# Attention phase: softmax denominator partial sums regrouped, one addition moved to an accumulating DMA, denominator matmuls and weight-quantisation steps rescheduled

A Trainium2 kernel in raw Bass, reviewed for correctness before it was run.

## The reference

~~~python
import numpy as np
import jax
import jax.numpy as jnp
def _softmax(x, axis=-1):
    return jax.nn.softmax(x, axis=axis)
def _gelu(x):
    return jax.nn.gelu(x, approximate=True)
def _silu(x):
    return jax.nn.silu(x)
def _sigmoid(x):
    return jax.nn.sigmoid(x)
def _layernorm(x, axis=-1, eps=1e-05):
    m = jnp.mean(x, axis=axis, keepdims=True)
    v = jnp.var(x, axis=axis, keepdims=True)
    return (x - m) / jnp.sqrt(v + eps)
def _scatter_add(tgt, idx, src, axis=0):
    return tgt.at[idx].add(src)
def _segment_sum(src, seg, n):
    return jax.ops.segment_sum(src, seg, n)
kernel_name = 'mk_seq_preln_d1_jaxref_r2_9c740d'
def setup_inputs(seed: int=0):
    np.random.seed(seed)
    _w = jnp.asarray
    def _L0_attn_setup():
        import jax, jax.numpy as jnp
        import numpy as np
        D_MODEL, N_HEADS = (512, 16)
        D_H = D_MODEL // N_HEADS
        D_HR = D_H // 2
        D_LATENT = 128
        THETA = 10000.0
        def rope(x, theta=THETA):
            S, d = (x.shape[-2], x.shape[-1])
            inv = theta ** (-jnp.arange(0, d, 2, dtype=jnp.float32) / d)
            ang = jnp.arange(S, dtype=jnp.float32)[:, None] * inv
            cos, sin = (jnp.cos(ang), jnp.sin(ang))
            x1, x2 = (x[..., 0::2], x[..., 1::2])
            r1 = x1 * cos - x2 * sin
            r2 = x1 * sin + x2 * cos
            return jnp.stack([r1, r2], axis=-1).reshape(x.shape)
        key = jax.random.key(seed)
        ks = jax.random.split(key, 9)
        s = lambda fan_in: 1.0 / np.sqrt(fan_in)
        return {'x': jax.random.normal(ks[0], (4, 1024, D_MODEL), jnp.float32), 'W_DQ': jax.random.normal(ks[1], (D_MODEL, D_LATENT), jnp.float32) * s(D_MODEL), 'W_UQ': jax.random.normal(ks[2], (D_LATENT, N_HEADS * D_H), jnp.float32) * s(D_LATENT), 'W_QR': jax.random.normal(ks[3], (D_LATENT, N_HEADS * D_HR), jnp.float32) * s(D_LATENT), 'W_DKV': jax.random.normal(ks[4], (D_MODEL, D_LATENT), jnp.float32) * s(D_MODEL), 'W_UK': jax.random.normal(ks[5], (D_LATENT, N_HEADS * D_H), jnp.float32) * s(D_LATENT), 'W_UV': jax.random.normal(ks[6], (D_LATENT, N_HEADS * D_H), jnp.float32) * s(D_LATENT), 'W_KR': jax.random.normal(ks[7], (D_MODEL, D_HR), jnp.float32) * s(D_MODEL), 'W_O': jax.random.normal(ks[8], (N_HEADS * D_H, D_MODEL), jnp.float32) * s(N_HEADS * D_H)}
    _L0_attn_in = _L0_attn_setup()
    def _L0_ffn_setup():
        import jax, jax.numpy as jnp
        import numpy as np
        BLOCK = 16
        _GRID = jnp.array([0.0, 0.5, 1.0, 1.5, 2.0, 3.0, 4.0, 6.0], dtype=jnp.float32)
        _MID = jnp.array([0.25, 0.75, 1.25, 1.75, 2.5, 3.5, 5.0], dtype=jnp.float32)
        def fp4_quant_dequant(x):
            shape = x.shape
            xb = x.reshape(shape[:-1] + (shape[-1] // BLOCK, BLOCK))
            scale = jnp.max(jnp.abs(xb), axis=-1, keepdims=True) / 6.0
            scale = jnp.maximum(scale, jnp.float32(1e-12))
            xn = xb / scale
            idx = jnp.searchsorted(_MID, jnp.abs(xn))
            q = _GRID[idx] * jnp.sign(xn) * scale
            return q.reshape(shape)
        def fp4_linear(x, w):
            xq = fp4_quant_dequant(x)
            wq = fp4_quant_dequant(w)
            return jnp.einsum('bsk,nk->bsn', xq, wq)
        key = jax.random.key(seed)
        k1, k2, k3, k4 = jax.random.split(key, 4)
        H, I = (512, 1408)
        x = jax.random.normal(k1, (4, 2048, H), dtype=jnp.float32)
        w_gate = jax.random.normal(k2, (I, H), dtype=jnp.float32) * 0.02
        w_up = jax.random.normal(k3, (I, H), dtype=jnp.float32) * 0.02
        w_down = jax.random.normal(k4, (H, I), dtype=jnp.float32) * 0.02
        return {'x': x, 'w_gate': w_gate, 'w_up': w_up, 'w_down': w_down}
    _L0_ffn_in = _L0_ffn_setup()
    _d = {'L0_attn_x': _L0_attn_in['x'], 'L0_attn_W_DQ': _L0_attn_in['W_DQ'], 'L0_attn_W_UQ': _L0_attn_in['W_UQ'], 'L0_attn_W_QR': _L0_attn_in['W_QR'], 'L0_attn_W_DKV': _L0_attn_in['W_DKV'], 'L0_attn_W_UK': _L0_attn_in['W_UK'], 'L0_attn_W_UV': _L0_attn_in['W_UV'], 'L0_attn_W_KR': _L0_attn_in['W_KR'], 'L0_attn_W_O': _L0_attn_in['W_O'], 'L0_ffn_w_gate': _L0_ffn_in['w_gate'], 'L0_ffn_w_up': _L0_ffn_in['w_up'], 'L0_ffn_w_down': _L0_ffn_in['w_down']}
    _x0 = _d['L0_attn_x']
    _d['L0_attn_x'] = jax.random.normal(jax.random.fold_in(jax.random.key(seed), 1), (8, 1024, 512), dtype=_x0.dtype)
    del _x0
    return _d
def reference(L0_attn_x, L0_attn_W_DQ, L0_attn_W_UQ, L0_attn_W_QR, L0_attn_W_DKV, L0_attn_W_UK, L0_attn_W_UV, L0_attn_W_KR, L0_attn_W_O, L0_ffn_w_gate, L0_ffn_w_up, L0_ffn_w_down):
    def _L0_attn_ref(x, W_DQ, W_UQ, W_QR, W_DKV, W_UK, W_UV, W_KR, W_O):
        import jax, jax.numpy as jnp
        import numpy as np
        D_MODEL, N_HEADS = (512, 16)
        D_H = D_MODEL // N_HEADS
        D_HR = D_H // 2
        D_LATENT = 128
        THETA = 10000.0
        def rope(x, theta=THETA):
            S, d = (x.shape[-2], x.shape[-1])
            inv = theta ** (-jnp.arange(0, d, 2, dtype=jnp.float32) / d)
            ang = jnp.arange(S, dtype=jnp.float32)[:, None] * inv
            cos, sin = (jnp.cos(ang), jnp.sin(ang))
            x1, x2 = (x[..., 0::2], x[..., 1::2])
            r1 = x1 * cos - x2 * sin
            r2 = x1 * sin + x2 * cos
            return jnp.stack([r1, r2], axis=-1).reshape(x.shape)
        B, S, _ = x.shape
        d_qk = D_H + D_HR
        c_q = x @ W_DQ
        Qc = (c_q @ W_UQ).reshape(B, S, N_HEADS, D_H).transpose(0, 2, 1, 3)
        Qr = (c_q @ W_QR).reshape(B, S, N_HEADS, D_HR).transpose(0, 2, 1, 3)
        Qr = rope(Qr)
        c_kv = x @ W_DKV
        Kc = (c_kv @ W_UK).reshape(B, S, N_HEADS, D_H).transpose(0, 2, 1, 3)
        Kr = rope((x @ W_KR)[:, None, :, :])
        Kr = jnp.broadcast_to(Kr, (B, N_HEADS, S, D_HR))
        V = (c_kv @ W_UV).reshape(B, S, N_HEADS, D_H).transpose(0, 2, 1, 3)
        Q = jnp.concatenate([Qc, Qr], axis=-1)
        K = jnp.concatenate([Kc, Kr], axis=-1)
        scores = jnp.einsum('bhqd,bhkd->bhqk', Q, K)
        scores = jnp.clip(scores, -80.0, 80.0)
        causal = jnp.tril(jnp.ones((S, S), dtype=bool))
        scores = jnp.where(causal, scores, -jnp.inf)
        weights = jax.nn.softmax(scores / jnp.sqrt(jnp.float32(d_qk)), axis=-1)
        attn = jnp.einsum('bhqk,bhkd->bhqd', weights, V)
        attn = attn.transpose(0, 2, 1, 3).reshape(B, S, N_HEADS * D_H)
        return attn @ W_O
    def _L0_ffn_ref(x, w_gate, w_up, w_down):
        import jax, jax.numpy as jnp
        import numpy as np
        BLOCK = 16
        _GRID = jnp.array([0.0, 0.5, 1.0, 1.5, 2.0, 3.0, 4.0, 6.0], dtype=jnp.float32)
        _MID = jnp.array([0.25, 0.75, 1.25, 1.75, 2.5, 3.5, 5.0], dtype=jnp.float32)
        def fp4_quant_dequant(x):
            shape = x.shape
            xb = x.reshape(shape[:-1] + (shape[-1] // BLOCK, BLOCK))
            scale = jnp.max(jnp.abs(xb), axis=-1, keepdims=True) / 6.0
            scale = jnp.maximum(scale, jnp.float32(1e-12))
            xn = xb / scale
            idx = jnp.searchsorted(_MID, jnp.abs(xn))
            q = _GRID[idx] * jnp.sign(xn) * scale
            return q.reshape(shape)
        def fp4_linear(x, w):
            xq = fp4_quant_dequant(x)
            wq = fp4_quant_dequant(w)
            return jnp.einsum('bsk,nk->bsn', xq, wq)
        gate = fp4_linear(x, w_gate)
        y = fp4_linear(x, w_up)
        h = jax.nn.silu(gate) * y
        return fp4_linear(h, w_down)
    x = L0_attn_x
    x = x + _L0_attn_ref(_layernorm(x, axis=-1), L0_attn_W_DQ, L0_attn_W_UQ, L0_attn_W_QR, L0_attn_W_DKV, L0_attn_W_UK, L0_attn_W_UV, L0_attn_W_KR, L0_attn_W_O)
    x = x + _L0_ffn_ref(_layernorm(x, axis=-1), L0_ffn_w_gate, L0_ffn_w_up, L0_ffn_w_down)
    return x
_drawn_inputs = setup_inputs
def setup_inputs(seed=0):
    import zlib
    import numpy as np
    out = dict(_drawn_inputs(seed))
    spreads = {}
    factors = {}
    for name, (base, spread) in spreads.items():
        noise = np.random.default_rng([zlib.crc32(name.encode()), seed]).standard_normal(out[name].shape)
        drawn = base * np.exp(spread * noise) if base else spread * noise
        out[name] = jnp.asarray(drawn.astype(out[name].dtype))
    for name, factor in factors.items():
        out[name] = (out[name] * factor).astype(out[name].dtype)
    return out
~~~

## The kernel before

This version passed the check below.

Parts that the change does not touch are left out, as marked.

~~~python
from contextlib import ExitStack
import numpy as np
import concourse.bass as bass
from concourse import mybir
F32 = mybir.dt.float32
F32R = mybir.dt.float32r
I32 = mybir.dt.int32
U8 = mybir.dt.uint8
ALU = mybir.AluOpType
ACT = mybir.ActivationFunctionType
AX_X = mybir.AxisListType.X
P = 128
BANK = 512
S = 1024
D = 512
HEADS, DH, DR = 16, 32, 16
LAT = 128
DC = D // P
NI = 4
GROUPS = HEADS // NI
F = 1408
FC = F // P
QB = 16
LN_EPS = 1e-5
CLIP = 80.0
SCALE = 1.0 / float(np.sqrt(np.float32(DH + DR)))
P_MAX = float(np.exp(CLIP * SCALE))
P_MIN = float(np.exp(-CLIP * SCALE))
def rope_tables():
# ... lines 30 to 33 left out
    turn = np.tile(np.concatenate([-sin, sin]), (P // DR, 1))
    planes = [np.tile(-sin, (reps, 1)), np.tile(cos, (reps, 1)), np.tile(sin, (reps, 1)), turn]
# ... lines 36 to 38 left out
MAGIC = float(2 ** 22)
TIES = float(1.0 - 2.0 ** -23)
MIN_SCALE = float(np.float32(1e-12))
SIXTH = float(np.float32(1.0) / np.float32(6.0))
EXPONENT, TOP_MANTISSA = 0x7F800000, 0x00400000
SCALES_STEPS, ROUND_STEPS = 4, 3
def blocks_of(ap):
    return ap.rearrange("p (n e) -> p n e", e=QB)
def spread(scales, n):
    return scales.unsqueeze(2).to_broadcast([P, n, QB])
def fp4_scales(dve, x, amax, scale, inv, sem, base):
    dve.tensor_reduce(amax, blocks_of(x), AX_X, ALU.max, apply_absolute_value=True).then_inc(sem, 1)
    own(dve, sem, base + 1)
    dve.tensor_scalar(scale, amax, SIXTH * MAGIC, MIN_SCALE * MAGIC, ALU.mult, ALU.max).then_inc(sem, 1)
    own(dve, sem, base + 2)
    dve.reciprocal(inv, scale).then_inc(sem, 1)
    own(dve, sem, base + 3)
    dve.tensor_scalar(inv, inv, TIES, None, ALU.mult).then_inc(sem, 1)
CODE_ZERO = 64.0
CODE_STEP = float(2 ** 23)
CODES = 4
CONSTANT_BYTES = float(np.frombuffer(bytes([64] * CODES), np.float32)[0])
def fp4_half_scales(dve, x, amax, scale, inv, sem, base):
    dve.tensor_reduce(amax, blocks_of(x), AX_X, ALU.max, apply_absolute_value=True).then_inc(sem, 1)
    own(dve, sem, base + 1)
    dve.tensor_scalar(scale, amax, SIXTH / 2, MIN_SCALE / 2, ALU.mult, ALU.max).then_inc(sem, 1)
    own(dve, sem, base + 2)
    dve.reciprocal(inv, scale).then_inc(sem, 1)
    own(dve, sem, base + 3)
    dve.tensor_scalar(inv, inv, TIES / CODE_STEP, None, ALU.mult).then_inc(sem, 1)
def fp4_round(dve, y, big, tmp, sem, base):
    bits = big.bitcast(I32)
    dve.tensor_scalar(bits, bits, EXPONENT, TOP_MANTISSA, ALU.bitwise_and, ALU.bitwise_or).then_inc(sem, 1)
    own(dve, sem, base + 1)
    dve.scalar_tensor_tensor(out=tmp, in0=big, scalar=1.5, in1=y, op0=ALU.max, op1=ALU.add).then_inc(sem, 1)
    own(dve, sem, base + 2)
    dve.scalar_tensor_tensor(out=y, in0=big, scalar=1.5, in1=tmp, op0=ALU.max, op1=ALU.subtract,
                             reverse1=True).then_inc(sem, 1)
RING1 = 4
EDGE = 8
# ... lines 79 to 81 left out
FREED_BY_ACT = ["K0", "K1", "Q0", "Q1", "V0", "V1"]
FREED_BY_DVE = ["C0", "C1", "KR", "X0", "X1", "R"]
STORES1 = 14 * 16
class Front:
    def __init__(self, nc, ctx, t):
        def sb(name, shape, dt=F32):
            return ctx.enter_context(nc.sbuf_tensor("sb_" + name, shape, dt, side="right"))
        def sem(name):
            return ctx.enter_context(nc.semaphore(name))
# ... lines 91 to 97 left out
        WP = t["w_all"].shape[-1]
# ... lines 99 to 135 left out
def projections(nc, t, B, front):
    with ExitStack() as ctx:
        def sb(name, shape, dt=F32):
            return ctx.enter_context(nc.sbuf_tensor("sb_" + name, shape, dt))
        def sem(name):
            return ctx.enter_context(nc.semaphore(name))
        O_LAT, O_KR, O_UQ, O_UK, O_UV, O_QR = 0, 1024, 1536, 2048, 2560, 3072
        NW = O_QR + 256
        ring = [ctx.enter_context(nc.psum_tensor(f"p1_ring{i}", [P, 2, BANK], F32)) for i in range(RING1)]
# ... lines 145 to 169 left out
        WP = t["w_all"].shape[-1]
# ... lines 171 to 296 left out
        def _(pool):
# ... lines 298 to 300 left out
            def inverse_deviation(m):
# ... lines 302 to 305 left out
                own(pool, s_rstd, m * 2 + 2)
                pool.tensor_tensor(shift[:], negmean[:], rstd[:], ALU.mult).then_inc(s_rstd, 1)
            inverse_deviation(0)
            inverse_deviation(1)
# ... lines 310 to 314 left out
            def body(n, b, half, last):
                for k, name in enumerate(("KR", "R")):
# ... lines 317 to 322 left out
                    (freed_last if last else freed)(pool, n, name)
                    pool.tensor_tensor(a, a, b_, ALU.add).then_inc(rope_sum, 1)
                    pool.wait_ge(rope_hi, n * 2 + k + 1)
                    pool.tensor_tensor(lo, a, hi, ALU.subtract).then_inc(rope_lo, 1)
                    if name == "KR" and not is_last(b):
                        inverse_deviation(n + 2)
            blocks(pool, body)
        @block.scalar
        def _(act):
# ... lines 332 to 356 left out
            def body(n, b, half, last):
                units = units_of(last)
                act.wait_ge(stored[half], b * STORES1 + STORES1)
                for name in units:
                    number = unit(n, units.index(name))
                    ps = ring[slot(units, name)]
                    if name[0] == "C":
                        act.wait_ge(ps_ready, number + 1)
                        act.copy(c_hi[:, int(name[1])], ps[:, 0]).then_inc(act_hi, 1)
                    elif name[0] == "X":
                        round_x(int(name[1]), number, slot(units, name))
# ... lines 368 to 387 left out
        def _(dve):
# ... lines 389 to 392 left out
            def row_stats(m):
# ... lines 394 to 402 left out
                if not (isinstance(m, int) and m == 0):
                    dve.wait_ge(s_rstd, m * 2 + 1)
                dve.tensor_scalar(negmean[:], moments[:, :, 0], -1.0, None, ALU.mult).then_inc(s_stat, 1)
                dve.tensor_scalar(vareps[:], moments[:, :, 1], LN_EPS, None, ALU.add).then_inc(s_stat, 1)
            def rest_of_x(u, where, hi_count, free_count):
                dve.wait_ge(act_hi, hi_count)
# ... lines 409 to 419 left out
            dve.tensor_tensor(w_lo[:, 0:O_KR], w_raw[:, 0:O_KR], w_hi[:, 0:O_KR].bitcast(F32),
                              ALU.subtract).then_inc(s_wlo, 1)
            dve.wait_ge(s_w, 5 * 16)
            krw = w_raw[:, O_KR:O_UQ].rearrange("p (c n) -> p c n", c=DC)
# ... lines 424 to 433 left out
            dve.tensor_tensor(w_lo[:, O_KR:NW], w_raw[:, O_KR:NW], w_hi[:, O_KR:NW].bitcast(F32),
                              ALU.subtract).then_inc(s_wlo, 1)
            own(dve, s_wlo, 2)
            row_stats(1)
            y = blocks_of(piece_y[:])
            def quantise_first(n):
# ... lines 440 to 444 left out
                dve.tensor_tensor(y, blocks_of(piece_in[:]), spread(piece_inv[:], WP // QB),
                                  ALU.mult).then_inc(piece_ready, 1)
            def quantise_rest(n):
                own(dve, piece_ready, n + 1)
                dve.tensor_scalar(piece_big[:], piece_y[:], MAGIC, None, ALU.mult).then_inc(piece_magic, 1)
                own(dve, piece_magic, n + 1)
                fp4_round(dve, piece_y[:], piece_big[:], piece_tmp[:], piece_rounded, n * ROUND_STEPS)
                own(dve, piece_rounded, n * ROUND_STEPS + ROUND_STEPS)
                dve.tensor_tensor(y, y, spread(piece_scale[:], WP // QB), ALU.mult).then_inc(piece_done, 1)
            def body(n, b, half, last):
                units = units_of(last)
                his = [u for u in HI1 if u in units]
                for name in units:
# ... lines 458 to 461 left out
                    if name[0] == "C":
                        k = int(name[1])
                        dve.wait_ge(act_hi, hi_count)
                        dve.tensor_tensor(c_lo[:, k], ps[:, 0], c_hi[:, k].bitcast(F32),
                                          ALU.subtract).then_inc(dve_free, 1)
                    elif name == "KR":
                        pos = slice(half * BANK, (half + 1) * BANK)
# ... lines 469 to 471 left out
                        dve.tensor_tensor(turned_kr[:, 1, :], ps[32:32 + DR, 0, :], rope[32:32 + DR, 3, pos],
                                          ALU.mult).then_inc(dve_free, 1)
                    elif name == "R":
                        pos = slice(half * BANK, (half + 1) * BANK)
# ... lines 476 to 479 left out
                        dve.tensor_tensor(turned[:, 1], ps[:, 1, :].unsqueeze(1).to_broadcast([P, 2, BANK]),
                                          rope[:, 0:2, pos], ALU.mult).then_inc(dve_free, 1)
                        if not last:
                            quantise_rest(n)
# ... lines 484 to 495 left out
        def _(pe):
# ... lines 497 to 512 left out
            def body(n, b, half, last):
                units = units_of(last)
                for place, name in enumerate(units):
# ... lines 516 to 546 left out
                    else:
                        for s in range(2):
                            tok = slice((2 * int(name[1]) + s) * P, (2 * int(name[1]) + s + 1) * P)
                            i = three(ps[:, s, :], [((ckv[0][:, tok], ckv[1][:, tok]),
                                                     (w_hi[:, O_UV:O_QR], w_lo[:, O_UV:O_QR]))])
                    i.then_inc(ps_ready, 1)
            pe.wait_ge(s_wlo, 1)
            blocks(pe, body)
RING2 = 3
PROBS = 6
HALF = S // BANK
STEPS = [(half, j, max(0, P * (j - 4 * half))) for half in range(HALF) for j in range(4 * half + 4)]
NS = len(STEPS)
LOADS2 = 4 * 16
SUMS = [(4, 5), (6, 7)]
TOTAL_STEP = NS - 1
WARM_UP = 32
TOTAL = "total"
DENOMS = [0, 1, 2, 3, 8, 9, 10, 11, TOTAL]
DENOMS_AT = {3: [0], 4: [1], 5: [2], 6: [3], 9: [8], 11: [9]}
DENOMS_NEXT = [10, 11, TOTAL]
DENOMS_HALF = 4
DENOM_STEP = 6
LATE_SLOTS = 4
FIRST_LATE = 28
LATE = {28: 7, 29: 8, 30: 9, 31: 10, 32: 2, 33: 1}
def slot_of(n):
    return LATE[n] if n >= FIRST_LATE else n % PREP_SLOTS
def used_in(n):
    return sum(slot_of(m) == slot_of(n) for m in range(n))
CHUNK = 2 * NI * S // P
class Ahead:
    def __init__(self, nc, ctx, t):
        def sb(name, shape, dt=F32):
            return ctx.enter_context(nc.sbuf_tensor("sb_" + name, shape, dt))
        def sem(name):
            return ctx.enter_context(nc.semaphore(name))
# ... lines 584 to 596 left out
        self.ps_od = ctx.enter_context(nc.psum_tensor("ps_od", [P, 2, BANK], F32))
# ... lines 598 to 630 left out
    def divide_tile(self, pool, i, inverses, loads):
        pool.wait_ge(self.in_loaded[i], loads)
        pool.wait_ge(self.inv_loaded, inverses)
        at = self.at_in[:, i]
        pool.tensor_tensor(at, at, self.inv_in[:], ALU.mult).then_inc(self.at_divided, 1)
    def load_chunk(self, sp, a):
        sp.dma_start(self.chunk[:], self.dn[a]).then_inc(self.chunk_loaded, 16)
    def invert_chunk(self, dve):
        dve.reciprocal(self.chunk[:], self.chunk[:]).then_inc(self.chunk_inverted, 1)
    def store_chunk(self, sp, a):
# ... lines 641 to 644 left out
def attention(nc, t, B, front, ahead):
    with ExitStack() as ctx:
        def sb(name, shape, dt=F32):
            return ctx.enter_context(nc.sbuf_tensor("sb_" + name, shape, dt))
        def sem(name):
            return ctx.enter_context(nc.semaphore(name))
        scores = [ctx.enter_context(nc.psum_tensor(f"scores{i}", [P, 2, BANK], F32)) for i in range(RING2)]
# ... lines 652 to 666 left out
        WP = t["w_all"].shape[-1]
# ... lines 668 to 678 left out
        raw_split = sem("raw_split")
        loaded = front.loaded
        half_stored = STORES1 * (B + 1)
        sc_ready = sem("sc_ready")
        sc_free = sem("sc_free")
        clipped = sem("clipped")
        summed = sem("summed")
        pv_done = ahead.pv_done
        denoms_done = ahead.denoms_done
        o_free = sem("o_free")
        d_free = sem("d_free")
        total = sem("total")
        at_stored = [sem(f"at_stored{h}") for h in range(HALF)]
        d_stored = [sem(f"d_stored{h}") for h in range(HALF)]
        dn_v = t["dn"].rearrange("a p c -> (a p c)").rearrange("(g i q) -> g i q", i=NI, q=S)
        G2 = 2 * B
        def probs(k):
            k = k % PROBS
            return low_probs[:, k] if k < PROBS - 2 else high_probs[:, k - (PROBS - 2)]
        def groups(eng, body):
            body(0, 0, True, False)
            body(0, 1, False, False)
            if G2 > 2:
                with eng.Fori(1, G2 - 1, 1) as it2:
                    body(it2, 0, False, False)
                    body(it2, 1, False, False)
            body(G2 - 1, 0, False, False)
            body(G2 - 1, 1, False, True)
        def following(it2, s):
            return (it2, 1) if s == 0 else (it2 + 1, 0)
        def preceding(it2, s):
            return (it2, 0) if s == 1 else (it2 - 1, 1)
        def step_no(it2, s, k):
            return it2 * (2 * NS) + (s * NS + k)
        def half_no(it2, s, half):
            return it2 * 4 + (2 * s + half)
        def sums(it2, s, n):
            return it2 * (4 * len(SUMS)) + (s * len(SUMS) + n) * 2
        def denom_no(it2, s, n):
            return it2 * (2 * len(DENOMS)) + (s * len(DENOMS) + n)
        def totals(it2, s):
            return it2 * 4 + s * 2
        block = ctx.enter_context(nc.Block())
        @block.sync
        def _(sp):
            def load_raw(it2, s):
                g = it2 * 2 + s
                sp.wait_ge(raw_split, g * 2 + 2)
                front.load_raw(sp, g)
            def load(it2, s):
                g = it2 * 2 + s
# ... lines 730 to 735 left out
            def store_piece(it2):
                sp.wait_ge(w_done, it2 + 1)
                sp.dma_start(t["wq_all"][2 * B + it2], w_sb[:]).then_inc(w_stored, 16)
            def store(it2, s, half):
                sp.wait_ge(o_free, half_no(it2, s, half) + 2)
# ... lines 741 to 752 left out
            load(0, 1)
            def body(it2, s, first, last):
                if not first:
                    store(*preceding(it2, s), 1)
                    if not last:
                        sp.wait_ge(pv_done, step_no(it2, s, 0) + PROBS)
                        load(*following(it2, s))
                if s == 1 and not (isinstance(it2, int) and it2 == 0):
# ... lines 761 to 783 left out
                if s == 0:
                    if not (isinstance(it2, int) and it2 == G2 - 1):
                        sp.wait_ge(w_y, it2 + 1)
                        load_piece(it2 + 1)
                else:
                    store_piece(it2)
            groups(sp, body)
            sp.wait_ge(w_stored, 16 * (G2 + 1))
            for h in range(HALF):
                sp.wait_ge(at_stored[h], 16 * (2 * G2 + 1 - h))
                sp.wait_ge(d_stored[h], 16 * (2 * G2 + 1 - h))
            sp.wait_ge(ahead.chunk_stored, 16 * (G2 + 1))
        @block.gpsimd
        def _(pool):
            ahead.divide_tile(pool, 0, 16 * NI, 16)
        @block.scalar
        def _(act):
            act.sem_inc(sc_free, RING2)
            act.sem_inc(o_free, 1)
            act.sem_inc(d_free, 1)
            act.sem_inc(ahead.chunk_stored, 32)
            def round_raw(it2, s, k):
                act.wait_ge(raw_loaded, it2 * 64 + (s * 32 + 32))
                act.copy((k_hi, q_hi)[k][s][:], kq_raw[:, k]).then_inc(raw_rounded, 1)
            for h in range(HALF):
                act.sem_inc(at_stored[h], 16)
                act.sem_inc(d_stored[h], 16)
            act.sem_inc(w_stored, 16)
            def exponentials(it2, s, k, first, between=None):
                number = step_no(it2, s, k)
                off = STEPS[k][2]
                if first and PROBS - 2 <= k < PROBS:
                    act.wait_ge(front.stored[k - (PROBS - 2)], half_stored)
                act.wait_ge(pv_done, number + 1)
                if k >= PROBS and k - PROBS in DENOMS:
                    act.wait_ge(denoms_done, denom_no(it2, s, DENOMS.index(k - PROBS) + 1))
                if k < PROBS and k - PROBS + NS in DENOMS and not first:
                    act.wait_ge(denoms_done, denom_no(*preceding(it2, s), DENOMS.index(k - PROBS + NS) + 1))
                for n, x in enumerate(SUMS):
                    if k - PROBS in x:
                        act.wait_ge(summed, sums(it2, s, n + 1))
                    if k - PROBS + NS in x and not first:
                        act.wait_ge(summed, sums(*preceding(it2, s), n + 1))
                for pair in range(2):
                    act.wait_ge(sc_ready, number * 2 + (pair + 1))
                    act.activation(probs(k)[:, 2 * pair:2 * pair + 2, off:BANK],
                                   scores[(2 * k + pair) % RING2][:, :, off:BANK], ACT.Exp,
                                   scale=SCALE).then_inc(sc_free, 1)
                    if pair == 0 and between is not None:
                        copy_out(*between)
            def copy_denominators(it2, s, half):
                act.wait_ge(denoms_done, denom_no(it2, s, len(DENOMS) if half else DENOMS_HALF))
                act.wait_ge(d_stored[1 - half], it2 * 32 + (s * 16 + 16 + 16 * half))
                act.copy(d_sb[:], ps_d).then_inc(d_free, 1)
            def copy_out(it2, s, half):
                act.wait_ge(pv_done, step_no(it2, s, NS if half else 4) + PROBS)
                act.wait_ge(at_stored[half], it2 * 32 + (s * 16 + 16))
                act.copy(o_sb[:, half, :], ps_o).then_inc(o_free, 1)
            round_raw(0, 0, 0)
            round_raw(0, 0, 1)
            exponentials(0, 0, 0, True)
            def body(it2, s, first, last):
                for k in range(NS):
                    between = None
                    if k == 0 and not first:
                        between = (*preceding(it2, s), 1)
                    if k == 4:
                        between = (it2, s, 0)
                    if k + 1 < NS:
                        exponentials(it2, s, k + 1, first, between)
                    elif not last:
                        exponentials(*following(it2, s), 0, False)
                    if k == 0 and not first:
                        copy_denominators(*preceding(it2, s), 1)
                    if k == DENOM_STEP:
                        copy_denominators(it2, s, 0)
                    if k in (1, 2) and not last:
                        round_raw(*following(it2, s), k - 1)
                    if k == 2 and s == 1:
                        act.wait_ge(w_y, it2 + 1)
                        act.mul(w_big[:], w_sb[:], MAGIC).then_inc(w_magic, 1)
                    if last and 7 <= k < 7 + GROUPS:
                        if k == 7:
                            act.wait_ge(ahead.s_wo, 16)
                        act.copy(ahead.wo_hi[:, k - 7], ahead.x1[:, k - 7]).then_inc(ahead.s_wo_hi, 1)
# ... lines 869 to 873 left out
        def _(dve):
            dve.wait_ge(s_cst, 3)
            def clip(it2, s, k):
# ... lines 877 to 887 left out
                if off_rest < BANK:
                    pr = probs(k)[:, :, off_rest:BANK]
                    i = dve.tensor_scalar(pr, pr, P_MAX, P_MIN, ALU.min, ALU.max)
                i.then_inc(clipped, 1)
            def add_up(it2, s, n, pair, first):
                a, b = SUMS[n]
                own(dve, clipped, step_no(it2, s, b) + 1)
                if not first:
                    dve.wait_ge(denoms_done, denom_no(it2, s, 0))
                heads = slice(2 * pair, 2 * pair + 2)
                dve.tensor_tensor(added[:, n, heads], probs(a)[:, heads], probs(b)[:, heads],
                                  ALU.add).then_inc(summed, 1)
            def add_sums(it2, s, pair):
                own(dve, summed, sums(it2, s, 1) + (pair + 1))
                heads = slice(2 * pair, 2 * pair + 2)
                dve.tensor_tensor(added[:, 0, heads], added[:, 0, heads], added[:, 1, heads], ALU.add).then_inc(total, 1)
            def rest_of_raw(it2, s, k):
                dve.wait_ge(raw_rounded, it2 * 4 + (s * 2 + k + 1))
                dve.tensor_tensor((k_lo, q_lo)[k][s][:], kq_raw[:, k], (k_hi, q_hi)[k][s][:].bitcast(F32),
                                  ALU.subtract).then_inc(raw_split, 1)
            dve.sem_inc(raw_split, 2)
            rest_of_raw(0, 0, 0)
            rest_of_raw(0, 0, 1)
            clip(0, 0, 0)
            def rest_of_wo(c):
                dve.wait_ge(ahead.s_wo_hi, c + 1)
                dve.tensor_tensor(ahead.wo_lo[:, c], ahead.x1[:, c], ahead.wo_hi[:, c].bitcast(F32),
                                  ALU.subtract).then_inc(ahead.s_wo_lo, 1)
            def body(it2, s, first, last):
                scaled = it2 * SCALES_STEPS
# ... lines 918 to 920 left out
                for k in range(NS):
# ... lines 922 to 925 left out
                    if k == 0 and s == 0:
                        dve.wait_ge(w_loaded, it2 * 16 + 16)
                        dve.tensor_reduce(w_amax[:], blocks_of(w_in[:]), AX_X, ALU.max,
                                          apply_absolute_value=True).then_inc(w_scaled, 1)
                    elif k == 3 and s == 1:
                        if not last:
                            rest_of_raw(*following(it2, s), 0)
                        dve.wait_ge(w_magic, it2 + 1)
                        dve.tensor_scalar(w_bits, w_bits, EXPONENT, TOP_MANTISSA, ALU.bitwise_and,
                                          ALU.bitwise_or).then_inc(w_rounded, 1)
                    elif k == 1 and s == 0:
                        own(dve, w_scaled, scaled + 1)
                        dve.tensor_scalar(w_scale[:], w_amax[:], SIXTH * MAGIC, MIN_SCALE * MAGIC, ALU.mult,
                                          ALU.max).then_inc(w_scaled, 1)
                    elif k == 4 and s == 1:
                        if not last:
                            rest_of_raw(*following(it2, s), 1)
                        own(dve, w_rounded, rounded + 1)
                        dve.scalar_tensor_tensor(out=w_tmp[:], in0=w_big[:], scalar=1.5, in1=w_sb[:], op0=ALU.max,
                                                 op1=ALU.add).then_inc(w_rounded, 1)
                    elif k == 2 and s == 0:
                        own(dve, w_scaled, scaled + 2)
                        dve.reciprocal(w_inv[:], w_scale[:]).then_inc(w_scaled, 1)
                    elif k == 10 and s == 1:
                        add_sums(it2, s, 1)
                        own(dve, w_rounded, rounded + 2)
                        dve.scalar_tensor_tensor(out=w_sb[:], in0=w_big[:], scalar=1.5, in1=w_tmp[:], op0=ALU.max,
                                                 op1=ALU.subtract, reverse1=True).then_inc(w_rounded, 1)
                    elif k == 3:
                        if not last:
                            rest_of_raw(*following(it2, s), 0)
                        own(dve, w_scaled, scaled + 3)
                        dve.tensor_scalar(w_inv[:], w_inv[:], TIES, None, ALU.mult).then_inc(w_scaled, 1)
                    elif k == 4:
                        if not last:
                            rest_of_raw(*following(it2, s), 1)
                    elif k == 5:
                        add_up(it2, s, 0, 0, first)
                    elif k == 6:
                        add_up(it2, s, 0, 1, first)
                    elif k == 7:
                        add_up(it2, s, 1, 0, first)
                    elif k == 8:
                        add_up(it2, s, 1, 1, first)
                    elif k == 9:
                        add_sums(it2, s, 0)
                        if s == 1 and not (isinstance(it2, int) and it2 == 0):
                            dve.wait_ge(ahead.chunk_loaded, it2 * 16)
                            ahead.invert_chunk(dve)
                    elif k == 10:
                        add_sums(it2, s, 1)
                    elif k == 11 and s == 0:
                        own(dve, w_scaled, scaled + 4)
                        if first:
                            dve.wait_ge(front.piece_stored, 16 * (2 * B + 1))
                        dve.wait_ge(w_stored, it2 * 16 + 16)
                        dve.tensor_tensor(w, blocks_of(w_in[:]), spread(w_inv[:], WP // QB), ALU.mult).then_inc(w_y, 1)
                    elif k == 11:
                        own(dve, w_rounded, rounded + 3)
                        dve.tensor_tensor(w, w, spread(w_scale[:], WP // QB), ALU.mult).then_inc(w_done, 1)
                    if last and k >= NS - GROUPS:
                        rest_of_wo(k - (NS - GROUPS))
            groups(dve, body)
        @block.tensor
        def _(pe):
            pe.sem_inc(pv_done, PROBS)
            pe.wait_ge(s_cst, 3)
            for n in range(WARM_UP):
                pe.matmul(ps_d[0:DH, 0:DH], ones[:], bound[:, 0:DH], start=True, stop=True)
            def score(it2, s, k):
                number = step_no(it2, s, k)
                half, j, off = STEPS[k]
                if k == 0:
# ... lines 999 to 1011 left out
            def weigh(it2, s, k):
                number = step_no(it2, s, k)
                half, j, off = STEPS[k]
                pe.wait_ge(clipped, number + 1)
                if j == 0:
                    pe.wait_ge(o_free, half_no(it2, s, half) + 1)
# ... lines 1018 to 1023 left out
            def denominators(it2, s, k):
# ... lines 1025 to 1029 left out
                else:
                    pe.wait_ge(clipped, step_no(it2, s, k) + 1)
                    src, off = probs(k), STEPS[k][2]
                start = n in (0, DENOMS_HALF)
# ... lines 1034 to 1038 left out
                mm.then_inc(denoms_done, 1)
            score(0, 0, 0)
            def body(it2, s, first, last):
                for k in range(NS):
                    if k + 1 < NS:
                        score(it2, s, k + 1)
                    elif not last:
                        score(*following(it2, s), 0)
                    if k > 0:
                        weigh(it2, s, k - 1)
                    elif not first:
                        weigh(*preceding(it2, s), NS - 1)
                        for x in DENOMS_NEXT:
                            denominators(*preceding(it2, s), x)
                    for x in DENOMS_AT.get(k, ()):
                        denominators(it2, s, x)
            groups(pe, body)
            weigh(G2 - 1, 1, NS - 1)
            for x in DENOMS_NEXT:
                denominators(G2 - 1, 1, x)
RING3 = 4
UNITS3 = ["WO", "HT0", "G0", "HT1", "G1", "G2", "XT", "DN"]
UNITS3_BEFORE = ["WO", "XT"]
UNITS3_FIRST = ["WO", "G0", "G1", "XT", "G2"]
UNITS3_LAST = [u for u in UNITS3 if u not in ("WO", "XT")]
UNITS3_AFTER = ["HT0", "HT1", "DN"]
TILES = S // P
UNROLL3 = 4
PREP_SLOTS = 7
GATE_JOBS = 2 * FC
SLICES = [(0, 512), (512, 1024), (1024, F)]
HT_CHUNKS = [(0, 8), (8, FC)]
X_STEPS = SCALES_STEPS + 1 + ROUND_STEPS
def feed_forward(nc, t, B, ahead):
    with ExitStack() as ctx:
        def sb(name, shape, dt=F32):
            return ctx.enter_context(nc.sbuf_tensor("sb_" + name, shape, dt))
        def sem(name):
            return ctx.enter_context(nc.semaphore(name))
        ring = [ctx.enter_context(nc.psum_tensor(f"p3_ring{i}", [P, 2, BANK], F32)) for i in range(RING3 - 1)]
# ... lines 1079 to 1301 left out
        def _(pool):
# ... lines 1303 to 1306 left out
            pool.memset(code_zero[:], CODE_ZERO).then_inc(constants, 1)
            pool.memset(h_scale[:, F // QB:], 1.0).then_inc(constants, 1)
            for i in range(4):
                pool.sem_inc(stored[i], 16)
            def divide(q, r):
                ahead.divide_tile(pool, r % 2, count(q, r, 16 * NI, 16 * NI), count(q, r // 2 * 2, 8, 16))
            def rest_of_attention(q, r):
                pool.wait_ge(at_rounded, count(q, r, 1, 1))
                pool.tensor_tensor(at_lo[:], at_in[:, r % 2], at_hi[:].bitcast(F32), ALU.subtract).then_inc(at_rest, 1)
            def inverse_deviation(q, r):
                pool.wait_ge(ln_steps, count(q, r, 3, 2))
                pool.tensor_tensor(negmean[:], moments[:, 0:1], minus[:], ALU.mult).then_inc(s_rstd, 1)
                pool.wait_ge(ln_steps, count(q, r, 3, 3))
                pool.tensor_tensor(rstd[:], vareps[:], mhalf[:], ALU.pow).then_inc(s_rstd, 1)
                own(pool, s_rstd, count(q, r, 3, 3))
                pool.tensor_tensor(shift[:], negmean[:], rstd[:], ALU.mult).then_inc(s_rstd, 1)
            def hidden_y(q, r, s):
                a, b = SLICES[s]
                x = blocks_of(h[:, a:b])
                pool.wait_ge(h_scaled, count(q, r, 3 * SCALES_STEPS, (s + 1) * SCALES_STEPS))
                pool.tensor_tensor(x, x, spread(h_inv[:, a // QB:b // QB], (b - a) // QB), ALU.mult).then_inc(h_y, 1)
            divide(0, 1)
            inverse_deviation(0, 0)
# ... lines 1330 to 1474 left out
        def _(dve):
# ... lines 1476 to 1479 left out
            def residual(q, r, it):
                ps = read_out(*it, "WO")
                dve.wait_ge(ahead.x_loaded[r % 2], count(q, r // 2 * 2, 8, 16))
                x = x1[:, r % 4, :]
                dve.tensor_tensor(x, ps[:, 0, :], x, ALU.add).then_inc(ps_free, 1)
                own(dve, ps_free, number(*it, "WO") + RING3 + 1)
                dve.bn_stats(stats[:], x).then_inc(ln_steps, 1)
# ... lines 1487 to 1489 left out
                own(dve, ln_steps, count(q, r, 3, 2))
                dve.tensor_scalar(vareps[:], moments[:, 1:2], LN_EPS, None, ALU.add).then_inc(ln_steps, 1)
            def x_to_y(q, r):
                n = count(q, r, X_STEPS)
# ... lines 1494 to 1497 left out
                x = blocks_of(xq[:])
                dve.tensor_tensor(x, x, spread(x_inv[:], D // QB), ALU.mult).then_inc(x_chain, 1)
            def x_to_q(q, r):
                n = count(q, r, X_STEPS, 1 + SCALES_STEPS)
# ... lines 1502 to 1512 left out
            def hidden(q, r, s):
                a, b = SLICES[s]
                ps = ring[where(q, r, f"G{s}")]
                dve.wait_ge(silu_done, count(q, r, 3, s + 1))
                dve.tensor_tensor(h[:, a:b], ps[:, 1, 0:b - a], h[:, a:b], ALU.mult).then_inc(ps_free, 1)
                own(dve, ps_free, number(q, r, f"G{s}") + RING3 + 1)
                n = slice(a // QB, b // QB)
# ... lines 1520 to 1537 left out
            def rest_of_x(q, r):
                dve.wait_ge(x_hi, count(q, r, 1, 1))
                dve.tensor_tensor(xt_lo[:], x_values, xt_hi[:].bitcast(F32), ALU.subtract).then_inc(x_rest, 1)
            def rest_of_hidden(q, r, j):
                a, b = HT_CHUNKS[j]
                dve.wait_ge(ht_rounded, count(q, r, 2, j + 1))
                dve.tensor_tensor(ht_lo[:, a:b], values(j), ht_hi[:, a:b].bitcast(F32), ALU.subtract).then_inc(ht_rest, 1)
            def result(q, r):
                ps = read_out(q, r + 1, "DN")
                x = x1[:, r % 4, :]
                dve.tensor_tensor(x, ps[:, 0, :], x, ALU.add).then_inc(ps_free, 1)
            def rest_of_job(n):
                d_hi, d_lo = split_at(n)
                dve.wait_ge(hi, n + 1)
                dve.tensor_tensor(d_lo, job_out(n), d_hi.bitcast(F32), ALU.subtract).then_inc(lo, 1)
            dve.wait_ge(constants, 3)
            dve.tensor_tensor(at_lo[:], at_in[:, 0], at_hi[:].bitcast(F32), ALU.subtract).then_inc(at_rest, 1)
            for n in range(GATE_JOBS):
                rest_of_job(n)
# ... lines 1557 to 1570 left out
            def first_tile():
# ... lines 1572 to 1585 left out
                round_hidden(0, 0, 2)
                dve.wait_ge(ahead.chunk_loaded, 16 * 2 * B)
                ahead.invert_chunk(dve)
            def body(q, r):
# ... lines 1590 to 1625 left out
        def _(pe):
# ... lines 1627 to 1629 left out
            PASSES = ((0, 0), (0, 1), (1, 0))
# ... lines 1631 to 1677 left out
            def turn_weights(n):
                w = jobs[n][3]
                pe.wait_ge(ahead.loads[slot_of(n)], 16 * (used_in(n) + 1))
                if n >= GATE_JOBS:
                    pe.wait_ge(lo, max(GATE_JOBS, n - 1))
                elif n >= RING3:
                    pe.wait_ge(lo, n - RING3 + 1)
# ... lines 1685 to 1720 left out
def latent_attention_block(nc, x, w_dq, w_uq, w_qr, w_dkv, w_uk, w_uv, w_kr, w_o, w_all, ident, rope, out):
    B = x.shape[0]
    def scratch(name, shape):
        return nc.dram_tensor(name, shape, F32, kind="Internal").ap()
# ... lines 1725 to 1738 left out
_INS = ["L0_attn_x", "L0_attn_W_DQ", "L0_attn_W_UQ", "L0_attn_W_QR", "L0_attn_W_DKV", "L0_attn_W_UK",
        "L0_attn_W_UV", "L0_attn_W_KR", "L0_attn_W_O"]
_FFN = ["L0_ffn_w_gate", "L0_ffn_w_up", "L0_ffn_w_down"]
def kernel(**inputs):
# ... lines 1743 to 1753 left out
    args = [nc.dram_tensor(name, a.shape, _mybir.dt.from_np(a.dtype), kind="ExternalInput").ap()
            for name, a in arrays.items()]
    out = nc.dram_tensor("out_0_dram", inputs["L0_attn_x"].shape, F32, kind="ExternalOutput").ap()
# ... lines 1757 to 1760 left out
~~~

## The change

The denominators of the second query half are to cost fewer matmuls: key blocks 4 to 8 are summed into one tile before the ones-matmul, where only 4 to 7 were before. To spare the Vector engine, block 6 is added into `added[:, 0]` by an accumulating DMA issued from GpSimd, while DVE adds the pairs (4, 5) and (7, 8). The remaining denominator matmuls (TOTAL, 9, 10, 11) move to step 1 of the next group, and the weight-quantisation steps move into the DVE slots that come free. The warm-up grows from 32 to 44 matmuls.

~~~diff
--- before.py
+++ after.py
@@ -557,15 +557,17 @@
 HALF = S // BANK
 STEPS = [(half, j, max(0, P * (j - 4 * half))) for half in range(HALF) for j in range(4 * half + 4)]
 NS = len(STEPS)
 LOADS2 = 4 * 16
-SUMS = [(4, 5), (6, 7)]
+SUMS = [(4, 5), (7, 8)]
+BY_DMA = 6
 TOTAL_STEP = NS - 1
-WARM_UP = 32
+WARM_UP = 44
 TOTAL = "total"
-DENOMS = [0, 1, 2, 3, 8, 9, 10, 11, TOTAL]
-DENOMS_AT = {3: [0], 4: [1], 5: [2], 6: [3], 9: [8], 11: [9]}
-DENOMS_NEXT = [10, 11, TOTAL]
+DENOMS = [0, 1, 2, 3, TOTAL, 9, 10, 11]
+DENOMS_AT = {3: [0], 4: [1], 5: [2], 6: [3]}
+DENOMS_NEXT = [TOTAL, 9, 10, 11]
+NEXT_STEP = 1
 DENOMS_HALF = 4
 DENOM_STEP = 6
 LATE_SLOTS = 4
 FIRST_LATE = 28
@@ -687,8 +689,11 @@
         denoms_done = ahead.denoms_done
         o_free = sem("o_free")
         d_free = sem("d_free")
         total = sem("total")
+        dma_added = sem("dma_added")
+        dma_ready = sem("dma_ready")
+        marker = sb("marker", [P, 1])
         at_stored = [sem(f"at_stored{h}") for h in range(HALF)]
         d_stored = [sem(f"d_stored{h}") for h in range(HALF)]
         dn_v = t["dn"].rearrange("a p c -> (a p c)").rearrange("(g i q) -> g i q", i=NI, q=S)
         G2 = 2 * B
@@ -713,8 +718,10 @@
         def half_no(it2, s, half):
             return it2 * 4 + (2 * s + half)
         def sums(it2, s, n):
             return it2 * (4 * len(SUMS)) + (s * len(SUMS) + n) * 2
+        def added_no(it2, s):
+            return it2 * 32 + (s * 16 + 16)
         def denom_no(it2, s, n):
             return it2 * (2 * len(DENOMS)) + (s * len(DENOMS) + n)
         def totals(it2, s):
             return it2 * 4 + s * 2
@@ -794,8 +801,16 @@
                 sp.wait_ge(d_stored[h], 16 * (2 * G2 + 1 - h))
             sp.wait_ge(ahead.chunk_stored, 16 * (G2 + 1))
         @block.gpsimd
         def _(pool):
+            pool.memset(marker[:], 0.0).then_inc(dma_ready, 1)
+            def body(it2, s, first, last):
+                pool.wait_ge(clipped, step_no(it2, s, BY_DMA) + 1)
+                pool.wait_ge(summed, sums(it2, s, 0) + 2)
+                own(pool, dma_ready, it2 * 2 + (s + 1))
+                pool.tensor_tensor(marker[:], marker[:], marker[:], ALU.add).then_inc(dma_ready, 1)
+                pool.dma_start(added[:, 0], probs(BY_DMA), accum_op=ALU.add).then_inc(dma_added, 16)
+            groups(pool, body)
             ahead.divide_tile(pool, 0, 16 * NI, 16)
         @block.scalar
         def _(act):
             act.sem_inc(sc_free, RING2)
@@ -818,8 +833,10 @@
                 if k >= PROBS and k - PROBS in DENOMS:
                     act.wait_ge(denoms_done, denom_no(it2, s, DENOMS.index(k - PROBS) + 1))
                 if k < PROBS and k - PROBS + NS in DENOMS and not first:
                     act.wait_ge(denoms_done, denom_no(*preceding(it2, s), DENOMS.index(k - PROBS + NS) + 1))
+                if k - PROBS + NS == BY_DMA and not first:
+                    act.wait_ge(dma_added, added_no(*preceding(it2, s)))
                 for n, x in enumerate(SUMS):
                     if k - PROBS in x:
                         act.wait_ge(summed, sums(it2, s, n + 1))
                     if k - PROBS + NS in x and not first:
@@ -852,9 +869,9 @@
                     if k + 1 < NS:
                         exponentials(it2, s, k + 1, first, between)
                     elif not last:
                         exponentials(*following(it2, s), 0, False)
-                    if k == 0 and not first:
+                    if k == NEXT_STEP and not first:
                         copy_denominators(*preceding(it2, s), 1)
                     if k == DENOM_STEP:
                         copy_denominators(it2, s, 0)
                     if k in (1, 2) and not last:
@@ -898,8 +915,9 @@
                 dve.tensor_tensor(added[:, n, heads], probs(a)[:, heads], probs(b)[:, heads],
                                   ALU.add).then_inc(summed, 1)
             def add_sums(it2, s, pair):
                 own(dve, summed, sums(it2, s, 1) + (pair + 1))
+                dve.wait_ge(dma_added, added_no(it2, s))
                 heads = slice(2 * pair, 2 * pair + 2)
                 dve.tensor_tensor(added[:, 0, heads], added[:, 0, heads], added[:, 1, heads], ALU.add).then_inc(total, 1)
             def rest_of_raw(it2, s, k):
                 dve.wait_ge(raw_rounded, it2 * 4 + (s * 2 + k + 1))
@@ -945,13 +963,8 @@
                                                  op1=ALU.add).then_inc(w_rounded, 1)
                     elif k == 2 and s == 0:
                         own(dve, w_scaled, scaled + 2)
                         dve.reciprocal(w_inv[:], w_scale[:]).then_inc(w_scaled, 1)
-                    elif k == 10 and s == 1:
-                        add_sums(it2, s, 1)
-                        own(dve, w_rounded, rounded + 2)
-                        dve.scalar_tensor_tensor(out=w_sb[:], in0=w_big[:], scalar=1.5, in1=w_tmp[:], op0=ALU.max,
-                                                 op1=ALU.subtract, reverse1=True).then_inc(w_rounded, 1)
                     elif k == 3:
                         if not last:
                             rest_of_raw(*following(it2, s), 0)
                         own(dve, w_scaled, scaled + 3)
@@ -962,28 +975,32 @@
                     elif k == 5:
                         add_up(it2, s, 0, 0, first)
                     elif k == 6:
                         add_up(it2, s, 0, 1, first)
-                    elif k == 7:
-                        add_up(it2, s, 1, 0, first)
-                    elif k == 8:
-                        add_up(it2, s, 1, 1, first)
-                    elif k == 9:
-                        add_sums(it2, s, 0)
-                        if s == 1 and not (isinstance(it2, int) and it2 == 0):
-                            dve.wait_ge(ahead.chunk_loaded, it2 * 16)
-                            ahead.invert_chunk(dve)
-                    elif k == 10:
-                        add_sums(it2, s, 1)
-                    elif k == 11 and s == 0:
+                    elif k == 7 and s == 0:
                         own(dve, w_scaled, scaled + 4)
                         if first:
                             dve.wait_ge(front.piece_stored, 16 * (2 * B + 1))
                         dve.wait_ge(w_stored, it2 * 16 + 16)
                         dve.tensor_tensor(w, blocks_of(w_in[:]), spread(w_inv[:], WP // QB), ALU.mult).then_inc(w_y, 1)
+                    elif k == 7:
+                        own(dve, w_rounded, rounded + 2)
+                        dve.scalar_tensor_tensor(out=w_sb[:], in0=w_big[:], scalar=1.5, in1=w_tmp[:], op0=ALU.max,
+                                                 op1=ALU.subtract, reverse1=True).then_inc(w_rounded, 1)
+                    elif k == 8:
+                        add_up(it2, s, 1, 0, first)
+                    elif k == 9:
+                        add_up(it2, s, 1, 1, first)
+                        if s == 1 and not (isinstance(it2, int) and it2 == 0):
+                            dve.wait_ge(ahead.chunk_loaded, it2 * 16)
+                            ahead.invert_chunk(dve)
+                    elif k == 10:
+                        add_sums(it2, s, 0)
                     elif k == 11:
-                        own(dve, w_rounded, rounded + 3)
-                        dve.tensor_tensor(w, w, spread(w_scale[:], WP // QB), ALU.mult).then_inc(w_done, 1)
+                        add_sums(it2, s, 1)
+                        if s == 1:
+                            own(dve, w_rounded, rounded + 3)
+                            dve.tensor_tensor(w, w, spread(w_scale[:], WP // QB), ALU.mult).then_inc(w_done, 1)
                     if last and k >= NS - GROUPS:
                         rest_of_wo(k - (NS - GROUPS))
             groups(dve, body)
         @block.tensor
@@ -1047,8 +1064,9 @@
                     if k > 0:
                         weigh(it2, s, k - 1)
                     elif not first:
                         weigh(*preceding(it2, s), NS - 1)
+                    if k == NEXT_STEP and not first:
                         for x in DENOMS_NEXT:
                             denominators(*preceding(it2, s), x)
                     for x in DENOMS_AT.get(k, ()):
                         denominators(it2, s, x)
~~~

## The check

The check is the build for the chip, then a run in the instruction-level simulator with its race detector on. The run must end, and the outputs must be finite and agree with the reference within bounds. The ways it can end:

A. it passes
B. a data race: two accesses to the same memory (SBUF, PSUM or DRAM) that nothing orders, a PSUM bank conflict among them
C. a semaphore race: a wait that different increments can meet, or an increment or clear that is not ordered with a wait and can change what the wait sees
D. deadlock or hang: instructions wait on each other for ever, whether the build finds the cycle, the simulator stops, or the run times out
E. NaN or inf turns up in an output or on the way
F. wrong values: finite, but they differ from the reference by more than the check allows
G. a read of memory that was never written or still holds another tile's data, or an access out of bounds
H. the build refuses the kernel: no space, an operand or instruction that the hardware rules do not allow, or a check of the builder such as low-precision accumulation
I. the chip stops the program with an error

## The review, before the run

The steps are k = 0..3 for half 0 and k = 4..11 for half 1. Offsets are zero for k = 4..8 and 128, 256, 384 for 9..11. Blocks 4 to 8 are therefore full width and may be summed. Block 8 holds a diagonal, but the old code already fed all of it to the ones-matmul after its clip.

**Accumulating DMA on `added[:, 0]`.** It reads and writes its destination, so both sides need ordering.
- Before it, Pool waits `summed >= sums(it2, s, 0) + 2`, which is both `add_up(0, …)` calls. It also waits `clipped >= step_no(it2, s, 6) + 1`.
- After it, `add_sums` waits `dma_added >= it2*32 + s*16 + 16`, exactly 16 per group.
- The next group's `add_up` waits `denoms_done >= denom_no(it2, s, 0)`. That implies TOTAL was read, hence `total`, hence this DMA. Only one such DMA is ever in flight, so partial increments cannot mix.
- `add_up(1, …)` writes `added[:, 1]`, which is disjoint.

**Reuse of the six probs slots.** Step k overwrites step k-6.
- k = 6..9 wait for denominators 0..3, and k = 10, 11 wait for SUMS[0].
- In the next group, k = 0 overwrites 6 and waits `dma_added`. k = 1, 2 overwrite 7, 8 and wait for SUMS[1]. k = 3..5 overwrite 9..11 and wait for `denoms_done` at indices 5..7.
- All twelve are covered, and the `pv_done` wait stays.

**Denominator counts.** DENOMS now has 8 entries. PE issues 0, 1, 2, 3 at k = 3..6, then TOTAL, 9, 10, 11, which is index order. TOTAL has index 4 = `DENOMS_HALF`, so it takes `start` over all 512 columns and 9..11 accumulate after it. By the Trainium skill's "PSUM — Partial Sum Buffer", the starting matmul must clear the written bits first; it does. Denominator 0 of the next group comes at k = 3, after the copy at ACT k = 1.

**Deadlock.**
- PE k = 1 runs `score(2)`, `weigh(0)`, then the four denominators. `score(2)` needs the exponentials of pairs 1 and 2. `weigh(0)` needs `copy_out` from ACT k = 0.
- ACT k = 1 runs `exponentials(2)`, then `copy_denominators`, then `round_raw`. `round_raw` needs an SP load issued one SP body earlier, behind that body's `store(preceding, 1)`. If that store also waits on `d_free`, the copy one group earlier has already supplied it, so this order closes no cycle.
- `exponentials(3)` waits for denominator 9, issued one PE step earlier.
- The next group's `exponentials(0)` waits on the DMA, which needs only DVE work up to k = 6.

**DVE schedule.** `add_up(1, 0)` at k = 8 has clip 8 behind it. `add_sums` at 10 and 11 give `total` two increments. The w chain keeps its order: the scale steps at k = 0..3, `w_y` at k = 7 (s = 0), `w_magic`, rounding at 3, 4 and 7 (s = 1), and `w_done` at 11. Its waits on `w_stored` and `front.piece_stored` are kept. The `elif` chain drops no case.

**Marker.** It is set to zero first. Pool waits `dma_ready >= it2*2 + s + 1` before each add: one from the memset and one per earlier group. The last increment has no waiter, so reuse of those bytes relies on the end of the block.

**Pool tail.** `divide_tile` now follows all groups. Its consumer is visible only in the next phase.

**Numerics.** There is one more fp32 addition per element, in a different order; the effect is negligible. The extra warm-up matmuls write `ps_d` before its first real start.

**Least trusted:** `pool.dma_start(added[:, 0], probs(BY_DMA), accum_op=ALU.add)`. The tile dtypes are not shown and are probably float32r. The skill's "DMA: Bandwidth & Descriptors" allows accumulation only from GpSimd, which is used, and counts any float32r destination as a cast, also GpSimd only. Nothing says the two may not combine. If the builder refuses that, the result is H. `add_sums` rewrites the tile on DVE before the matmul reads it, so the matmul does not consume the DMA result directly. The hidden part of `denominators` must also accept TOTAL as a starting entry, and space for `marker` and two semaphores is not visible.

Chances: A 0.71, B 0.07, C 0.02, D 0.04, E 0.01, F 0.04, G 0.01, H 0.09, I 0.01.

Forecast: A

## The result

The version passed the check. It also gave the right result on a Trainium2 chip.

## Which parts matter

Each of these was run through the same check:

- the change without its part at lines 798 to 822 (from `ahead.divide_tile(pool, 0, 16 * NI, 16)`) of the kernel before: deadlocked ("DeadlockException: Deadlock detected! / simulate(): machine quiescent with 8 timeline(s) still parked — deadlock: /   core 0 I-1672: parked on SemWait { wait: SyncWait { sync_type: semaphore, id: 177, ant_name: Some("d_free"), wait_mode: sem_ge_imm, wait_value: Some(3), wait_reg: None }, receive_overhead_ns: 0 }")
- the change without its part at lines 983 to 1051 (from `elif k == 11:`) of the kernel before: deadlocked ("DeadlockException: Deadlock detected! / simulate(): machine quiescent with 17 timeline(s) still parked — deadlock: /   core 0 I-1670: parked on SemWait { wait: SyncWait { sync_type: semaphore, id: 176, ant_name: Some("o_free"), wait_mode: sem_ge_imm, wait_value: Some(3), wait_reg: None }, receive_overhead_ns: 0 }")

## Why

The riskiest part is the accumulating DMA into `added[:, 0]`, which both reads and writes its destination.

**Before the DMA.** Pool waits `pool.wait_ge(summed, sums(it2, s, 0) + 2)`, so both DVE additions of blocks 4 and 5 are done. It also waits `pool.wait_ge(clipped, step_no(it2, s, BY_DMA) + 1)`, so the source is clipped.

**After the DMA.** `add_sums` waits `dve.wait_ge(dma_added, added_no(it2, s))`. Each group issues one DMA worth 16, and `added_no` gives 16, 32, 48 and so on. Only the full count lets `add_sums` touch `added[:, 0]`; `add_up(1, …)` writes the disjoint `added[:, 1]` without that wait.

**Source slot.** Block 6 is in slot 0, which step 0 of the next group overwrites. Block 6 has left `SUMS`, so that list no longer guards it; `act.wait_ge(dma_added, added_no(*preceding(it2, s)))` does. The `pv_done` wait covers PE's read, not the DMA's. Without the new wait alone, ACT could write while the DMA reads (not run).

**The run without the Pool body and the ACT wait** deadlocked. Only Pool's DMA raises `dma_added`. In the first group DVE reaches k = 10, enters `add_sums` and stops at its wait, so `total` is never raised there. In code order ACT's `copy_denominators` for half 1 comes later, at step 1 of the second group, and needs all eight denominators, TOTAL among them. `d_free` starts at 1 and reaches 2 with half 0. The parked wait for 3 fits SP's `store` of half 1, since `half_no(0, 0, 1) + 2` is 3. SP waits for ACT, ACT for PE, and PE for DVE.

**The run without the part from `elif k == 11:` onward** also deadlocked. If that part takes in the lines inserted just before that branch, as its start suggests, `add_up(1, …)` and `add_sums` are gone and `summed` stays at 2 in the first group. ACT's `exponentials` for step 1 of the second group waits for 4, because block 7 is in `SUMS[1]`. The `copy_out` that would raise `o_free` to 3 comes after that wait in the same call. SP's store waits on it.

DVE has a second stop there. With the first-half case moved to k = 7, the old `k == 11` body also runs for s = 0, where it waits for three rounding steps that s = 0 does not issue: two come in s = 1, and the third is left out with the inserted `elif k == 7:` branch. The run does not tell which stop bit first, nor does it test `NEXT_STEP` alone.

**Denominators.** `DENOMS` and PE's issue order agree: 0 to 3, then TOTAL, 9, 10, 11. TOTAL has index 4, so `start = n in (0, DENOMS_HALF)` makes it the starting matmul at full width. On the chip, issuing 9 to 11 before TOTAL, with `DENOMS` unchanged, would add them to the old sums and then let TOTAL's start drop them (not run).

**Reuse of `added`.** `add_up` waits `denoms_done >= denom_no(it2, s, 0)`, which is 8 for the second group, so TOTAL has been read.

The evidence does not settle whether the `marker` addition is needed, or what the warm-up of 44 changes (not run).

## On a chip

The Trainium skill's "DMA: Bandwidth & Descriptors" says an accumulating DMA reads its destination and writes it later, with nothing holding the bytes in between, so on silicon all rests on the semaphore waits around it. A simulator pass does not show that timing on the real DMA engines; here a run on a Trainium2 chip also gave the right result.

## The review in hindsight

The forecast of A was right. The step that decided it was tracing both sides of the accumulating DMA, together with the slot table in which "k = 0 overwrites 6 and waits `dma_added`". The first run with a part left out bears out that DVE depends on this DMA.

The largest doubt, H at 0.09 over an accumulating DMA on tiles that are "probably float32r", is closed by the pass for this instruction: the builder accepted it, but the tiles are float32, so the pass does not test a float32r destination. The remark "If that store also waits on `d_free`" was rightly left conditional; the parked wait for 3 fits it.

One small gap: the review said that the `elif` chain "drops no case", but did not note that the `if s == 1:` inside the new `k == 11` branch is what keeps the first half of a pair from waiting on rounding that has not happened.

## What to carry to other kernels

When an addition moves from an engine to an accumulating DMA, check at least these orders: the earlier writers of the source and the earlier readers and writers of the destination before the DMA, the destination's later readers and writers after the full 16, and the next overwrite of the source after the full 16. Check also that no second DMA in flight can fill the same count. When an item leaves a list that drives waits, find the new wait that guards its slot. When work moves between branches of one schedule, check that every increment another engine waits for is still issued in every group that the wait's count assumes, since a missing one ended in deadlock in both runs above.
